# A change to a kernel

A Trainium2 kernel in raw Bass. Each change is traced through the code before it is run; then its result is given, and at the end why.

## The inputs

The reference program's inputs, by name, type and shape:

~~~text
x: float32 [3125, 128]
src: int32 [100000]
dst: int32 [100000]
edge_attr_32: float32 [100000, 32]
edge_type_8: int32 [100000]
edge_weight: float32 [100000]
L0_gnn_weight: float32 [128, 128]
L0_gnn_bias: float32 [128]
L0_gnn_bn_gamma: float32 [128]
L0_gnn_bn_beta: float32 [128]
L1_gnn_weight: float32 [8, 128, 128]
L2_gnn_att: float32 [8, 32]
L3_gnn_Wq: float32 [128, 128]
L3_gnn_bq: float32 [128]
L3_gnn_Wk: float32 [128, 128]
L3_gnn_bk: float32 [128]
L3_gnn_Wv: float32 [128, 128]
L3_gnn_bv: float32 [128]
L3_gnn_We: float32 [32, 8]
L3_gnn_be: float32 [8]
L3_gnn_Wo: float32 [128, 128]
L3_gnn_bo: float32 [128]
~~~

## The kernel

This version passes the check below. Parts that the changes do not touch are left out, as marked.

~~~python
import concourse.bass as bass
from concourse import mybir
from contextlib import ExitStack
F32 = mybir.dt.float32
BF16 = mybir.dt.bfloat16
I32 = mybir.dt.int32
ALU = mybir.AluOpType
ACT = mybir.ActivationFunctionType
AXX = mybir.AxisListType.X
ENG = mybir.EngineType
P = 128
N = 3125
F = 128
E = 100000
# ... lines 15 to 17 left out
HD = F // HEADS
NB = -(-N // P)
# ... lines 20 to 22 left out
EP = 125
EP16 = 112
EC = E // EP
REC = 16
# ... lines 27 to 29 left out
BODY = 16
QUAD = 4
HALF = 8
T = -(-(E // P + 1 + NB) // BODY) * BODY
# ... lines 34 to 41 left out
ATT_ROUNDS = EC // ATT // ATT_STEPS
GROUPS = P * EC // P
MG_T = E // P
TC = -(-T // P)
LATE_TURNS = (4, 5, 0, 1, 2, 3, 6)
MSG = F + 1
NQ = T // QUAD
NH = T // HALF
T_FULL = -(-(E // P + 1 + NB - 1) // HALF) * HALF
NQ_FULL = T_FULL // QUAD
T_REAL = -(-E // P) + NB - 1
NH_FULL = T_FULL // HALF
RING = 6
SPAN = RING * HALF
QUADS = SPAN // QUAD
# ... lines 57 to 62 left out
ROUNDS = T // SPAN
CHUNKS = SPAN // BODY
SETS = -(-BODIES // QUAD)
N_BASES = BODIES * (QUAD + 1)
REL_BUFS = 7
SIDE = tuple(range(32, T_REAL - 24, 60))
# ... lines 69 to 74 stand in the diff
HALVES_B = -(-((E - P_CUT * EC) // P + NB) // HALF)
TM_A, TM_B = HALVES_A * HALF, HALVES_B * HALF
TM = TM_A + TM_B
NQ_A = -(-(P_CUT * EC // P + NB) // QUAD)
NQ_B = NQ_FULL - NQ_A
# ... lines 80 to 82 left out
ORDER = [q for a in range(NQ_A) for q in ([a] if a % 4 < 3 or a // 4 >= NQ_B else [a, NQ_A + a // 4])]
# ... lines 84 to 86 left out
GAT_PARTS = tuple(slice(QUAD * i, QUAD * i + QUAD) for i in range(FOURS - 2)) + (slice(QUAD * (FOURS - 2), NB),)
# ... lines 88 to 96 left out
PLACES = P * TM
assert LAST_Q * QUAD + QUAD - 1 >= E // P + QUAD - 1
assert P_CUT * EC % P == 0 and HALVES_A % 2 == 0 and sorted(ORDER) == list(range(NQ_FULL)) and B_COL >= BODIES * 5
assert EP * EC == E and EC % (2 * ATT * ATT_BUFS) == 0 and NB % 2 == 1 and T * REC * 4 <= 56 * 1024
assert SPAN * 2 * F + QUAD * F + 2 * QUAD * HEADS <= T * REC and SPAN * (F + 1) + AHEAD * HALF + (TURNED + HOTS) * QUAD * F + STAGES * QUAD * (F + 1) <= T * REC and ROUNDS * SPAN == T and RING % 2 == RING % AHEAD == 0
assert BODY * HEADS == P and CHUNKS == 3
def gnn(nc, a, out):
    ctx = ExitStack()
    with ctx:
        def sb(name, shape, dt=F32):
            return ctx.enter_context(nc.sbuf_tensor(name, shape, dt))
        def sem(name):
            return ctx.enter_context(nc.semaphore(name))
        def dram(name, shape, dt=F32):
            return nc.dram_tensor(name, shape, dt, kind="Internal").ap()
        rec = dram("rec", [P * EC, REC])
        rec2 = dram("rec2", [P * EC, REC])
        msgs_all = dram("msgs", [2 * PLACES, MSG])
        msgs = msgs_all[0:PLACES, :]
        turned_all = dram("turned_all", [NQ_FULL, P, QUAD * P])
        late_msgs = dram("late_msgs", [NQ_B, P, QUAD * MSG])
        side_all = dram("side_all", [len(SIDE), P], I32)
# ... lines 119 to 131 left out
        idx_a = sb("idx_a", [P, T + BODY], I32)
        idx_b = sb("idx_b", [P, T + BODY], I32)
        idx_ring = sb("idx_ring", [P, SPAN], I32)
        side_rows = sb("side_rows", [len(SIDE), P], I32)
# ... lines 136 to 180 left out
        bn = sb("bn", [P, 4, F])
# ... lines 182 to 198 left out
        msg_ring = work[:, 0:SPAN * MSG].rearrange("p (s w) -> p s w", w=MSG)
# ... lines 200 to 255 left out
        beside = bn[:, :, :].rearrange("p (s a) f -> p s (a f)", s=2)
# ... lines 257 to 268 left out
        place = onehot[:, :, :, :].rearrange("p a b c -> p (a b c)")[:, EC:2 * EC]
        flat_acc = acc[:, :, :].rearrange("p b f -> p (b f)")
        hits = hit, key_i.bitcast(F32), flat_acc[:, 0:EC]
        ranks = [psA[:, 4 * i:4 * i + 4, :].rearrange("p a b -> p (a b)")[:, 0:EC] for i in range(2)]
        unused = [hits[0], hits[1], flat_acc[:, 0:EC], flat_acc[:, 3 * T:3 * T + EC]]
        base_ps = psA[:, 2:4, :].rearrange("p a (b c) -> p (a b) c", c=P)
        ident = ident_w[:, HEADS:HEADS + P]
        place_i = acc[:, :, :].rearrange("p b f -> p (b f)")[:, 0:EC].bitcast(I32)
        sort_rec = acc[:, :, :].rearrange("p b f -> p (b f)")[:, EC:EC + HALF * REC].rearrange(
# ... lines 278 to 285 left out
        place_t2 = idx_a[:, 0:T]
        def bc(ap, n):
            return ap.rearrange("p (k o) -> p k o", o=1).to_broadcast([ap.shape[0], ap.shape[1], n])
        def rep(ap, n):
            return ap.rearrange("p (o k) -> p o k", o=1).to_broadcast([ap.shape[0], n, ap.shape[1]])
        def blocks_of(engine, row, first, n, top=NB):
            _, regs = nc.values_load_multi_w_load_instructions(
                maps[row:row + 1, bass.ds(first, n)], engines=[engine], min_val=0, max_val=top,
                skip_runtime_bounds_check_because="the tile map points to blocks 0 to NB")
# ... lines 295 to 302 left out
        row_zero = sem("row_zero")
# ... lines 304 to 328 left out
        gap_out = sem("gap_out")
        tail_out = sem("tail_out")
        group_in = [sem(f"group_in{i}") for i in range(TC)]
# ... lines 332 to 339 stand in the diff
        oht_rdy = sem("oht_rdy")
        got = sem("got")
        pool_turns = sem("pool_turns")
        quad_rdy = sem("quad_rdy")
# ... lines 344 to 390 left out
        bn_var = sem("bn_var")
        bn_sd = sem("bn_sd")
# ... lines 393 to 398 stand in the diff
        at_agg = {"0b": 0, "1": TM, "2": TM + T_FULL, "3": TM + 2 * T_FULL}
        at_added = {"2": 2 * HALF, "3": T_FULL + 4 * HALF}
        at_quad = {"2": NQ_A, "3": NQ_A + NQ_FULL}
        at_got = {"2": NQ_FULL, "3": 2 * NQ_FULL}
        at_oh = {"0a": 0, "0b": NQ_FULL, "1": NQ_FULL + TM // HALF, "2": 2 * NQ_FULL + TM // HALF,
                 "3": 3 * NQ_FULL + TM // HALF}
        put_turned = [len(range(i, NQ_FULL, TURNED)) if i < TURNED else 0 for i in range(RING)]
        seq_in = [put_turned[i] + len(range(i, TM // HALF, RING)) for i in range(RING)]
        oht_turns = [len(range(i, NQ_FULL, OHT)) for i in range(OHT)]
        quad_turns = [len(range(k, NQ_FULL, QUADS)) for k in range(QUADS)]
        def landed(n, q):
# ... lines 410 to 416 stand in the diff
        at_scaled = {"2": 0, "3": 2 * (BODIES - 1)}
        squares_at = {"bn": 0}
        tab_late = [len(range(i, NQ_B, TABS)) for i in range(TABS)]
        tab_1 = [len(range(i, NB, TABS)) + tab_late[i] for i in range(TABS)]
        tab_2 = [k + (i < len(GAT_STORES)) for i, k in enumerate(tab_1)]
        tab_at = {1: tab_1, 2: tab_2, 3: [k + (i < len(KV_PARTS)) for i, k in enumerate(tab_2)]}
        def attr_rounds(engine, start, stop, first, second, steps=range(ATT_STEPS)):
            def round_(g):
                for i in steps:
                    first(g, i)
# ... lines 427 to 437 left out
        at_blk = [sum(rows_by_act[:n]) for n in range(4)]
        at_rdy = [sum(k < NB for k in rows_by_act[:n]) for n in range(5)]
        ln_parts = [1, len(REL_PARTS), len(GAT_PARTS), 1]
        at_ln = [sum(ln_parts[:n]) for n in range(4)]
# ... lines 442 to 468 left out
        def late_wait(engine, q):
            engine.wait_ge(tab_out[(q - NQ_A) % TABS], 16 * ((q - NQ_A) // TABS + 1))
        def halves_due(q):
            return HALVES_A * max(q - NQ_A - SUM_LAG, 0) // NQ_B
        def quad_made(engine, q):
            if q < NQ_A:
                engine.wait_ge(quad_rdy, q + 1)
            else:
                engine.wait_ge(stage_rdy, q - NQ_A + 1)
# ... lines 478 to 482 left out
        def _(sp):
            def edge_rows(dst, name, done):
                for rows in (slice(0, EP16), slice(EP16, EP)):
                    sp.dma_start(dst[rows, :], a[name].rearrange("(p c) -> p c", c=EC)[rows, :]).then_inc(done, 16)
# ... lines 487 to 490 left out
            with nc.allow_non_contiguous_dma("one element of each partition's successor"):
                sp.dma_start(nxt[0:EP - 1, 0:1], a["dst"].rearrange("(p c) -> p c", c=EC)[1:EP, 0:1])\
# ... lines 493 to 495 left out
            attr_d = a["edge_attr_32"].rearrange("(p c) f -> p c f", c=EC)
            for i in range(ATT_BUFS):
                sp.dma_start(attr[0:EP, i, :, :], attr_d[:, i * ATT:(i + 1) * ATT, :]).then_inc(attr_in[i], 16)
            with sp.Fori(0, EC // ATT // ATT_BUFS - 1) as g:
                for i in range(ATT_BUFS):
                    sp.wait_ge(attr_t, g * ATT_BUFS + (i + 1))
                    sp.dma_start(attr[0:EP, i, :, :],
                                 attr_d[:, bass.ds(g * (ATT_BUFS * ATT) + (i + ATT_BUFS) * ATT, ATT), :])\
                        .then_inc(attr_in[i], 16)
            sp.wait_ge(recs_set, 1)
            sp.dma_start(rec.rearrange("(p c) w -> p (c w)", c=EC), work[:, 0:EC * REC]).then_inc(rec_out, 16)
            sp.wait_ge(rec_out, 16)
            sp.wait_ge(flag_set, 1)
            unsorted = sp.value_load(flag[0:1, 0:1], min_val=0, max_val=1)
            with sp.If(unsorted):
                sp.wait_ge(so_pass, 1)
                sp.dma_start(work[:, 0:EC * REC], rec2.rearrange("(p c) w -> p (c w)", c=EC)).then_inc(so_in, 16)
                sp.wait_ge(so_pass, 2)
# ... lines 514 to 526 stand in the diff
                m = int(n)
                width = ring.shape[2]
                rows = ()
                for q in range(NQ_FULL):
# ... lines 531 to 536 left out
                    i, k = divmod(q - SIDE_FROM, SIDE_STEPS)
                    if 0 <= i < len(SIDE_ATT):
                        if k == 0 and i >= 2:
                            sp.wait_ge(beside_out[i % 2], 16 * (at[i % 2] + i // 2))
                        if k % 2 == 0:
                            _, rows = nc.values_load_multi_w_load_instructions(
                                side_rows[i:i + 1, SIDE_ROWS * k:SIDE_ROWS * (k + 2)], engines=[ENG.SP], min_val=0,
                                max_val=NB * P - 1,
                                skip_runtime_bounds_check_because="the indices point to rows of the table")
                        for j in range(SIDE_ROWS):
                            row = SIDE_ROWS * k + j
                            sp.dma_start(beside[row:row + 1, i % 2, 0:width],
                                         table[bass.ds(rows[SIDE_ROWS * (k % 2) + j], 1), :]).then_inc(beside_in[i % 2], 16)
                    if 0 <= i - 1 < len(SIDE_ATT) and k == 0:
                        t = SIDE_ATT[i - 1]
                        sp.wait_ge(beside_in[(i - 1) % 2], 16 * P * (at[(i - 1) % 2] + (i - 1) // 2 + 1))
                        if t // QUAD >= QUADS:
                            sp.wait_ge(agg, at_agg[n] + QUAD * (t // QUAD + 1) - SPAN)
                        sp.dma_start(ring[:, t % SPAN, :], beside[:, (i - 1) % 2, 0:width])\
                            .then_inc(beside_out[(i - 1) % 2], 16)
# ... lines 557 to 563 stand in the diff
                if q >= NQ_A:
                    j = q - NQ_A
                    sp.wait_ge(stage_rdy, j + 1)
                    sp.dma_start(late_msgs[j], stage[:, j % STAGES, :, :].rearrange("p s w -> p (s w)"))\
                        .then_inc(stage_out[j % STAGES], 16)
            for i in range(TURNED):
# ... lines 570 to 586 stand in the diff
                sp.dma_start(rel_table.rearrange("(n r) f -> n (r f)", r=NREL)[b * P:(b + 1) * P, :],
                             rel_stage[:, b % TABS, :]).then_inc(tab_out[b % TABS], 16)
            for i in range(TABS):
                sp.wait_ge(tab_out[i], 16 * tab_at[1][i])
            for i, t in enumerate(SIDE):
                if t // QUAD >= QUADS:
                    sp.wait_ge(agg, at_agg["1"] + QUAD * (t // QUAD + 1) - SPAN)
                for g in range(0, P, BODY):
                    _, rows = nc.values_load_multi_w_load_instructions(
                        side_rows[i:i + 1, g:g + BODY], engines=[ENG.SP], min_val=0, max_val=NB * P * NREL - 1,
                        skip_runtime_bounds_check_because="the indices point to rows of the table")
# ... lines 598 to 604 stand in the diff
                    .then_inc(tab_out[i], 16)
            load_turned("2", gat_table, gat_ring)
            b0 = 0
            for i, k in enumerate(KV_PARTS):
# ... lines 609 to 623 left out
        def _(pool):
# ... lines 625 to 640 left out
                                    base=HD - 1, pattern=[[HD, HEADS]], channel_multiplier=-1)\
                .then_inc(iota_set, 1)
            nc.gpsimd.memset(bn[:, :, :], 0.0).then_inc(row_zero, 1)
            pool.wait_ge(work_free, 1)
            pool.wait_ge(h_t, NB)
            nc.gpsimd.memset(recs[:, :, POS_ + 1:REC], 0.0).then_inc(work_zero, 1)
            pool.wait_ge(row_zero, 1)
            pool.wait_ge(gap_set, 1)
            for b in range(2 * NB):
                nc.gpsimd.indirect_dma_start(
                    msgs, bass.IndirectOffsetOnAxis(ap=gap_i[:, 0, b:b + 1], axis=0),
                    bn[:, :, :].rearrange("p a f -> p (a f)")[:, 0:MSG], None,
                    bounds_check=PLACES - 1, oob_is_err=False).then_inc(gap_out, 16)
            pool.wait_ge(flag_set, 1)
            unsorted = pool.value_load(flag[0:1, 0:1], min_val=0, max_val=1)
            with pool.If(unsorted):
                pool.wait_ge(rec_out, 16)
                for n, target in enumerate((rec2, rec)):
                    pool.wait_ge(so_place, n + 1)
                    c0, s0 = n * 2 * (EC // HALF), n * 16 * HALF * (EC // HALF)
                    with pool.Fori(0, EC // HALF) as g:
                        nc.gpsimd.tensor_copy(sort_rec, recs[:, bass.ds(g * HALF, HALF), :]).then_inc(so_copy, 1)
                        nc.gpsimd.tensor_copy(idx_ring[:, 0:HALF], place_i[:, bass.ds(g * HALF, HALF)])\
                            .then_inc(so_copy, 1)
                        pool.wait_ge(so_copy, g * 2 + (c0 + 2))
                        pool.sem_inc(pool_turns, 1)
                        for j in range(HALF):
                            nc.gpsimd.indirect_dma_start(
                                target, bass.IndirectOffsetOnAxis(ap=idx_ring[:, j:j + 1], axis=0),
                                sort_rec[:, j, :], None, bounds_check=P * EC - 1, oob_is_err=False)\
                                .then_inc(so_sent, 16)
                        pool.wait_ge(so_sent, g * (16 * HALF) + (s0 + 16 * HALF))
                    pool.sem_inc(so_pass, 1)
            with pool.Else():
                pool.sem_inc(reload_ok, 1)
            pool.wait_ge(rec_out, 16)
            pool.wait_ge(map_set, 1)
            for c in range(TC):
                k = min(P, T - c * P)
                nc.gpsimd.indirect_dma_start(
                    group_rows[c][0:k, :], None, rec.rearrange("(g e) w -> g (e w)", e=P),
# ... lines 682 to 690 stand in the diff
                    pool.wait_ge(quad_rdy, q + 1)
                else:
                    late_wait(pool, q)
# ... lines 694 to 704 stand in the diff
            for i in range(TABS):
                pool.wait_ge(tab_out[i], 16 * tab_at[1][i])
            for q in range(NQ_FULL):
                if q >= QUADS:
                    pool.wait_ge(agg, at_agg["1"] + QUAD * (q + 1) - SPAN)
                for t in range(QUAD * q, min(QUAD * (q + 1), T_REAL)):
# ... lines 711 to 717 stand in the diff
                    nc.gpsimd.memset(acc[:, :, :], 0.0).then_inc(added, 2 * HALF)
                for i in range(TABS):
                    pool.wait_ge(tab_out[i], 16 * tab_at[n][i])
                for q in range(NQ_FULL):
                    if q >= QUADS:
                        pool.wait_ge(agg, at_agg[f"{n}"] + QUAD * (q + 1) - SPAN)
                    for t in range(QUAD * q, min(QUAD * (q + 1), T_REAL)):
# ... lines 725 to 731 stand in the diff
                .then_inc(x_in, 16)
            act.wait_ge(pads_set, 2)
            for rows in (slice(0, NLAST16), slice(NLAST16, NLAST)):
                act.dma_start(X[rows, NB - 1, :], a["x"][(NB - 1) * P:N, :][rows, :]).then_inc(x_in, 16)
# ... lines 736 to 741 left out
            def load_consts():
                load(w_rel[:], a["L1_gnn_weight"].rearrange("r i o -> i r o"))
                for i, n in enumerate(("Wq", "Wk", "Wv")):
                    load(wqkv[:, i, :], a["L3_gnn_" + n])
                load(wo[:], a["L3_gnn_Wo"])
                for i, n in enumerate(("L0_gnn_bias", "L0_gnn_bn_gamma", "L0_gnn_bn_beta",
# ... lines 748 to 762 left out
            def part_rows(n, i, bs, to):
# ... lines 764 to 766 left out
                return [lambda b=b: nc.scalar.activation(to(b), X[:, b, :], ACT.Relu, bias=col[:, 6, b:b + 1],
# ... lines 768 to 778 left out
            def soft_out(n, ex):
                ph = f"{n}"
                def apart(q):
                    if q >= QUADS:
                        act.wait_ge(agg, at_agg[ph] + QUAD * (q + 1 - QUADS))
                    for t in range(QUAD * q, QUAD * q + QUAD):
                        ins = nc.scalar.activation(span_oh[:, q % QUADS, t % QUAD, :], iota[:, :], ACT.Abs,
                                                   bias=dst_local[:, t:t + 1], scale=-1.0)
                    ins.then_inc(apart_rdy, 1)
                def together(q):
                    act.wait_ge(apart_rdy, (n - 1) * NQ_FULL + q + 1)
                    nc.scalar.activation(span_oh[:, q % QUADS, :, :], span_oh[:, q % QUADS, :, :], ACT.Relu,
                                         bias=ones[:, 0:1], scale=-1.0).then_inc(oh_rdy, 1)
                def body(i, k, q, linking):
                    done = at_chunk[ph] + i
# ... lines 794 to 802 left out
                    if k == 1 and i > 1 and 4 * (i - 2) + 2 < NQ_FULL:
                        act.wait_ge(ex_rdy, done - 1)
                        act.wait_ge(ends_rdy, min(done, at_chunk[ph] + BODIES))
# ... lines 806 to 816 left out
                    together(q)
                steps(body)
            std(1)
# ... lines 820 to 825 stand in the diff
                    transpose_out(0, b + 1)
                act.wait_ge(h_mm, b + 1)
                nc.scalar.activation(nodes[:, b, :], pout(b)[:, 0:F], ACT.Copy).then_inc(h_out, 1)
# ... lines 829 to 835 left out
            def biases_out(g, i):
                act.wait_ge(attr_mm, g * ATT_STEPS + (i + 1))
                nc.scalar.activation(recs[0:EP, bass.ds(g * (ATT_STEPS * ATT) + i * ATT, ATT), EE_:EE_ + HEADS],
# ... lines 839 to 853 left out
            for q in range(NQ_A, NQ_FULL):
                j, k = q - NQ_A, QUAD * (q % QUADS)
# ... lines 856 to 862 stand in the diff
            act.wait_ge(bn_var, 1)
            nc.scalar.activation(bn[:, 2, :], bn[:, 1, :], ACT.Sqrt).then_inc(bn_sd, 1)
            part_starts = [p.start for p in REL_PARTS]
            held = {"rows": []}
            def norm_next():
                if not held["rows"] and part_starts:
                    i = len(REL_PARTS) - len(part_starts)
                    part_starts.pop(0)
                    held["rows"] = part_rows(1, i, REL_PARTS[i], lambda b: H[:, b, :])
                if held["rows"]:
                    held["rows"].pop(0)()
# ... lines 874 to 920 left out
            for i, bs in enumerate(GAT_PARTS):
                for row in part_rows(2, i, bs, lambda b: acc[:, b, 0:F]):
                    row()
# ... lines 924 to 940 left out
        def _(pe):
# ... lines 942 to 984 left out
            def soft_pass(n, rows, width, sum_rows):
                ph = f"{n}"
                def fetch(q, blocks):
                    r = q % OHT
                    pe.wait_ge(msg_in[r], 16 * (seq_in[r] + (n - 2) * oht_turns[r] + q // OHT + 1))
                    pe.wait_ge(quad_rdy, at_quad[ph] + q - 1)
# ... lines 991 to 999 left out
                def sum_quad(q, places):
                    at = sum_set(q)
                    pe.wait_ge(added, at_added[ph] + QUAD * max(q - 1, 0))
                    zero_sums(at, True)
                    pe.wait_ge(oh_rdy, at_oh[ph] + q + 1)
# ... lines 1005 to 1011 left out
                def turn_scores(i, q):
                    pe.wait_ge(quad_rdy, at_quad[ph] + min(q, NQ_FULL))
                    pe.wait_ge(diff_rdy, at_chunk[ph] + i - 1)
                    nc.tensor.transpose(turn_bank[:, 0:P], sc_ring[:, (i - 1) % CHUNKS, :], ident).then_inc(sc_turned, 1)
                def turn_ends(i):
                    pe.wait_ge(ends_rdy, at_chunk[ph] + i)
                    pe.wait_ge(rescale_turned, at_chunk[ph] + i - 1)
# ... lines 1019 to 1021 left out
                def spread_carries(i):
                    pe.wait_ge(carry_rdy, at_chunk[ph] + i)
# ... lines 1024 to 1027 left out
                def turn_shifts(i):
                    pe.wait_ge(diff_rdy, at_chunk[ph] + i)
                    nc.tensor.transpose(link_bank[:, 64:64 + P], seg_a, ident).then_inc(diff_turned, 1)
                def turn_rescale(i):
                    pe.wait_ge(rescale_rdy, at_chunk[ph] + i)
                    pe.wait_ge(ex_rdy, at_chunk[ph] + i)
# ... lines 1034 to 1119 left out
            for s, (c, w) in enumerate(turns):
# ... lines 1121 to 1125 left out
                rows = group_rows[c].rearrange("p (e w) -> p e w", w=REC)
# ... lines 1127 to 1141 left out
            for i, q in enumerate(ORDER):
                if q >= NQ_A:
                    blocks = blocks_of(ENG.PE, 0, QUAD * q, QUAD)
                else:
                    if q % QUAD == 0:
                        regs = blocks_of(ENG.PE, 0, q * QUAD, BODY)
# ... lines 1148 to 1153 left out
                for j in range(QUAD):
                    ins = nc.tensor.matmul(ps_got[i % DEEP][:, j, :], onehot_tq[:, i % TURNED, j, :],
                                           nodes[:, bass.ds(blocks[j], 1), :], start=True, stop=True)
                ins.then_inc(got, 1)
            pe.wait_ge(stage_rdy, NQ_B)
            pe.wait_ge(quad_rdy, NQ_A)
            zero_blocks(True)
            for h in range(TM // HALF):
                if h % 2 == 0:
                    blocks = blocks_of(ENG.PE, 32, HALF * h, BODY) if h < HALVES_A else \
                        blocks_of(ENG.PE, 96, B_COL + HALF * (h - HALVES_A), BODY)
                pe.wait_ge(oh_rdy, at_oh["0b"] + h + 1)
                pe.wait_ge(msg_in[h % RING], 16 * (put_turned[h % RING] + h // RING + 1))
                for j in range(HALF):
                    ins = nc.tensor.matmul(block_sums[:, bass.ds(blocks[HALF * (h % 2) + j], 1), :],
# ... lines 1169 to 1173 left out
            for i, src in enumerate((H, H2)):
# ... lines 1175 to 1182 left out
                nc.tensor.matmul(psG[:, 1, 0, :], ones[:], bn[:, 1 + i, :], start=False, stop=True).then_inc(bn_mm, 1)
# ... lines 1184 to 1191 left out
            def spread_ends(i):
                row, half = (0, 0, P - 1, P - 1, 0)[i], slice((i % 2) * (T // 2), (i % 2 + 1) * (T // 2))
# ... lines 1194 to 1196 left out
                nc.tensor.matmul(spare_bank[0:HEADS, 0:what.shape[1]], ident[:, row:row + 1].to_broadcast([P, HEADS]), what,
# ... lines 1198 to 1201 left out
            for q in range(NQ_FULL):
                if q % QUAD == 0:
                    blocks = blocks_of(ENG.PE, 0, QUAD * q, BODY)
                    if 0 <= q - SET_AT < 4 * SETS:
                        turn_ids((q - SET_AT) // 4)
# ... lines 1207 to 1213 stand in the diff
                for j in range(QUAD):
                    ins = nc.tensor.matmul(block_sums[:, bass.ds(blocks[QUAD * (q % QUAD) + j], 1), :],
                                           rel_oh[:, q % REL_BUFS, j, :], row_ring[:, (QUAD * q + j) % SPAN, :],
# ... lines 1217 to 1232 left out
            soft_pass(2, lambda r: s_dst[:, bass.ds(r, 1), :], HEADS, lambda s: gat_ring[:, s, :])
            node_products(3, [wqkv[:, :, :]])
            soft_pass(3, lambda r: nodes[:, bass.ds(r, 1), :], F, lambda s: kv_ring[:, s, F - HEADS:2 * F])
            node_products(4, [wo[:]])
        @block.vector
        def _(dve):
# ... lines 1239 to 1272 left out
            def soft_pass(n, f0, weights, score):
                ph, d0 = f"{n}", (F if f0 == 0 else 0)
                def segments(ch):
                    dve.wait_ge(sc_turned, ch + (at_chunk[ph] + 1))
# ... lines 1277 to 1283 left out
                def carries(ch):
                    dve.wait_ge(ends_mm, ch + (at_chunk[ph] + 1))
# ... lines 1286 to 1299 left out
                def shifts(ch):
                    dve.wait_ge(carry_mm, ch + (at_chunk[ph] + 1))
# ... lines 1302 to 1318 left out
                def rescales(ch):
                    dve.wait_ge(rescale_exp, ch + (at_chunk[ph] + 1))
# ... lines 1321 to 1326 left out
                def scale_first(ch, block):
                    dve.wait_ge(rescale_turned, ch + (at_chunk[ph] + 1))
                    dve.wait_ge(added, ch * BODY + at_added[ph])
                    by = link_bank[:, 192:192 + HEADS]
                    rows = acc[:, bass.ds(block, 1), f0:f0 + F].rearrange("p o (h d) -> p (o h) d", d=HD)
                    V.tensor_tensor(rows, rows, bc(by, HD), ALU.mult).then_inc(scaled, 1)
                    den = acc[:, bass.ds(block, 1), d0:d0 + HEADS]
                    V.tensor_tensor(den, den, by.rearrange("p (o h) -> p o h", o=1), ALU.mult).then_inc(scaled, 1)
                def add_quad(q, base):
                    dve.wait_ge(agg, q * QUAD + (at_agg[ph] + QUAD))
                    dve.wait_ge(added, q * QUAD + at_added[ph])
                    at = acc[:, bass.ds(base, QUAD), :]
                    V.tensor_tensor(at, at, sum_sets[:, sum_set(q):sum_set(q) + QUAD, 0:F + HEADS], ALU.add)\
                        .then_inc(added, QUAD)
                def weigh(i, k, q):
                    if 0 <= q - 8 < NQ_FULL:
                        dve.wait_ge(ex_rdy, at_chunk[ph] + i - 1)
                        rows, ex = weights(QUAD * ((q - 8) % QUADS))
# ... lines 1345 to 1347 left out
                        rows = rows.rearrange("p s (h d) -> p s h d", d=HD)
                        V.tensor_tensor(rows, rows, ex.rearrange("p s (h o) -> p s h o", o=1)
                                        .to_broadcast([P, QUAD, HEADS, HD]), ALU.mult).then_inc(wgt_rdy, 1)
                held = {}
                def body(i, k, q, linking):
                    if k:
                        weigh(i, k, q)
                    if 0 <= q - 9 < NQ_FULL:
                        if k == 1:
                            held["bases"] = blocks_of(ENG.DVE, 96, (i - 2) * (QUAD + 1), QUAD, NBX - QUAD)
                            if i > 2:
                                dve.wait_ge(scaled, at_scaled[ph] + 2 * (i - 2))
                        add_quad(q - 9, held["bases"][(k - 1) % 4])
                    if k == 0 and i > 2:
                        scale_first(i - 2, blocks_of(ENG.DVE, 96, (i - 3) * (QUAD + 1) + QUAD, 1)[0])
                    if k == 0:
# ... lines 1364 to 1370 stand in the diff
                        score(q, sc_ring[:, i % CHUNKS, QUAD * HEADS * k:QUAD * HEADS * (k + 1)])
                    if linking:
# ... lines 1373 to 1376 left out
                dve.wait_ge(added, at_added[ph] + T_FULL)
# ... lines 1378 to 1409 left out
            V.memset(idx_a[:, T:T + BODY], 0)
            V.memset(idx_b[:, T:T + BODY], 0)
# ... lines 1412 to 1418 left out
            V.tensor_scalar(phase[:, 0:1], node_no_i[:], P_CUT, None, ALU.is_lt)
            V.tensor_scalar(phase[:, 1:2], node_no_i[:], P_CUT, None, ALU.is_ge)
# ... lines 1421 to 1427 left out
            V.tensor_tensor(hit[:, 0:EC - 1], dst_i[:, 0:EC - 1], dst_i[:, 1:EC], ALU.is_gt)
            V.tensor_tensor(vio[:, 1:2], dst_i[:, EC - 1:EC], nxt[:, 0:1], ALU.is_gt)
            drain()
            V.tensor_reduce(vio[:, 0:1], hit[:, 0:EC - 1], AXX, ALU.add)
# ... lines 1432 to 1511 left out
            V.tensor_scalar(gap_i[:, 0, :], gap[:, 0, :], float(PLACES), None, ALU.add).then_inc(gap_set, 1)
# ... lines 1513 to 1531 left out
            dve.wait_ge(bias_put, EC // ATT)
# ... lines 1533 to 1569 left out
            for m in range(3):
# ... lines 1571 to 1602 left out
                if m == 1:
                    continue
# ... lines 1605 to 1614 left out
            V.tensor_scalar(vio[:, 1:2], node_no[:], float(T), float(PLACES), ALU.mult, ALU.add)
# ... lines 1616 to 1629 left out
            V.scalar_tensor_tensor(idx_b[:, 0:T], map_rhs, float(NREL), fields[:, 2, :], ALU.mult, ALU.add)
# ... lines 1631 to 1638 left out
            V.scalar_tensor_tensor(fields[:, 0, :], fields[:, 0, :], float(TM), fields[:, 4, :], ALU.mult, ALU.add)
# ... lines 1640 to 1645 left out
            V.tensor_tensor(idx_a[:, 0:T], fields[:, 0, :], tile_no, ALU.add).then_inc(tiles_set, 1)
            def hot_deep(i):
# ... lines 1648 to 1650 left out
                V.tensor_tensor(onehot_q[:, i % HOTS, :, :], rep(iota[:, :], QUAD),
# ... lines 1652 to 1655 left out
            for i, q in enumerate(ORDER):
                if i + HOTS - 1 < NQ_FULL:
                    hot_deep(i + HOTS - 1)
                dve.wait_ge(got, i + 1)
# ... lines 1660 to 1666 stand in the diff
                    if j >= STAGES:
                        dve.wait_ge(stage_out[j % STAGES], 16 * (j // STAGES))
                V.tensor_tensor(to[:, :, 0:F], ps_got[i % DEEP],
                                bc(weight[:, QUAD * q:QUAD * q + QUAD], F), ALU.mult)
                V.tensor_copy(to[:, :, F], src_f[:, QUAD * q:QUAD * q + QUAD]).then_inc(made, 1)
            dve.wait_ge(tr_done, NQ_FULL)
            def prepare(h):
# ... lines 1674 to 1681 left out
                V.tensor_tensor(onehot[:, b, :, :], rep(iota[:, :], HALF), bc(local, P), ALU.is_equal).then_inc(oh_rdy, 1)
# ... lines 1683 to 1686 left out
            for h in range(AHEAD, TM // HALF):
# ... lines 1688 to 1690 left out
            V.tensor_scalar(idx_a[:, 0:T], src_f, float(NB * P - 1), None, ALU.min)
            for i in range(2):
                bs = nodes_part(i)
                dve.wait_ge(sums_done, i + 1)
                V.tensor_tensor(H[:, bs, :], block_sums[:, bs, :], rep(vecs[:, 0, :], bs.stop - bs.start), ALU.add)\
                    .then_inc(bn_in, 1)
            def fold(src, to):
                V.tensor_reduce(to, src[:, late.start:NB - 1, :].rearrange("p b f -> p f b"), AXX, ALU.add)\
                    .then_inc(bn_in, 1)
            drain()
            fold(H, bn[:, 1, :])
            dve.wait_ge(bn_mm, 1)
            V.tensor_scalar(bn[:, 0, :], psG[:, 1, 0, :], 1.0 / N, None, ALU.mult)
            drain()
            for i in range(2):
                bs = nodes_part(i)
                V.tensor_tensor(H[:, bs, :], H[:, bs, :], rep(bn[:, 0, :], bs.stop - bs.start), ALU.subtract)\
                    .then_inc(centred, 1)
            dve.wait_ge(squared, 2)
            fold(H2, bn[:, 2, :])
            dve.wait_ge(bn_mm, 2)
            V.tensor_scalar(bn[:, 1, :], psG[:, 1, 0, :], 1.0 / N, LN_EPS, ALU.mult, ALU.add).then_inc(bn_var, 1)
            dve.wait_ge(bn_sd, 1)
            V.reciprocal(bn[:, 3, :], bn[:, 2, :])
            drain()
            V.tensor_tensor(bn[:, 3, :], bn[:, 3, :], vecs[:, 1, :], ALU.mult)
# ... lines 1717 to 1722 left out
            for i, bs in enumerate(REL_PARTS):
                n = bs.stop - bs.start
                mid = bs.start + n // 2
                V.tensor_tensor(H[:, bs, :], H[:, bs, :], rep(bn[:, 3, :], n), ALU.mult)
# ... lines 1727 to 1793 left out
            for i in range(5):
                to = ids_row[i // 2][:, (i % 2) * (T // 2):(i % 2 + 1) * (T // 2)] if i < 4 else first_local
                dve.wait_ge(tile_ends, i + 1)
                V.tensor_copy(to, spare_bank[0:HEADS, 0:to.shape[1]]).then_inc(ends_copied, 1)
# ... lines 1798 to 1819 left out
            def gat_score(q, to):
# ... lines 1821 to 1825 left out
                V.scalar_tensor_tensor(to, raws[:, q % 2, :], 0.2, raws[:, q % 2, :], ALU.mult, ALU.max)\
                    .then_inc(quad_rdy, 1)
# ... lines 1828 to 1840 left out
            def kv_score(q, to):
# ... lines 1842 to 1847 left out
                V.scalar_tensor_tensor(to, raw, float(HD) ** -0.5, scores[:, QUAD * HEADS * q:QUAD * HEADS * (q + 1)],
                                       ALU.mult, ALU.add).then_inc(quad_rdy, 1)
# ... lines 1850 to 1870 left out
~~~

## The check

Each version is built for the chip and then run in the instruction-level simulator with its race detector on. The run must end, and the outputs must be finite and agree with the reference within bounds. A version can fail by a data race, a semaphore race, a deadlock, NaN or inf, wrong values, a read of memory that it has not written, or a refusal by the build. The simulator fills memory that was never written with NaN and refuses most reads of bytes that still belong to an earlier tile. The race detector takes semaphore waits and drains, with what follows from them, as order. Queue order serves between TensorE's matmuls and transposes, except in the row-tile case below; on another engine it does not order a compute instruction's write after an earlier compute instruction's read, whatever the distance. It also counts as data races, when nothing orders them, two engines on one PSUM bank and 32-partition quadrant, reads included; two matmuls from different row tiles of one tiling mode into one bank and quadrant; and two Pool instructions in which different Q7 cores both read or both write the same 16 partitions, the cores being counted from each operand's start partition. A wait on an engine's compute instruction covers its earlier compute instructions. Most reads of SBUF or PSUM bytes last written under another tensor's name are refused, padding included.

## Change 1, to the kernel above

~~~diff
--- before.py
+++ after.py
@@ -69,6 +69,8 @@
 SIDE_FROM, SIDE_STEPS = 5, 16
 SIDE_ROWS = P // SIDE_STEPS
 SIDE_ATT = tuple(QUAD * (SIDE_FROM + SIDE_STEPS * (i + 1) + 1) + QUAD - 1 for i in range(11))
+SIDE_L0_FROM, SIDE_L0_LAG = 12, 4
+SIDE_L0 = tuple(QUAD * (SIDE_L0_FROM - SIDE_L0_LAG + SIDE_STEPS * i) + QUAD - 1 for i in range(9))
 OHT = 4
 P_CUT = 100
 HALVES_A = -(-(P_CUT * EC // P + NB - 1) // HALF)
@@ -332,8 +334,7 @@
         group_t = sem("group_t")
         field_copy = [sem(f"field_copy{i}") for i in range(2)]
         tiles_set = sem("tiles_set")
-        quad_out = [sem(f"quad_out{i}") for i in range(QUADS)]
-        quad_in = [sem(f"quad_in{i}") for i in range(QUADS)]
+        quad_dma = [sem(f"quad_dma{i}") for i in range(QUADS)]
         msg_in = [sem(f"msg_in{i}") for i in range(RING)]
         oh_rdy = sem("oh_rdy")
         tr_done = sem("tr_done")
@@ -393,6 +394,8 @@
         out_done = sem("out_done")
         side_idx = sem("side_idx")
         side_in = [sem(f"side_in{i}") for i in range(4)]
+        apart_in = [sem(f"apart_in{i}") for i in range(2)]
+        apart_out = [sem(f"apart_out{i}") for i in range(2)]
         beside_in = [sem(f"beside_in{i}") for i in range(2)]
         beside_out = [sem(f"beside_out{i}") for i in range(2)]
         block = ctx.enter_context(nc.Block())
@@ -410,7 +413,8 @@
             k = q % QUADS
             rows = [[min(QUAD, T_REAL - QUAD * r) - sum(t // QUAD == r for t in beside_tiles)
                      for r in range(k, NQ_FULL, QUADS)] for beside_tiles in (SIDE, SIDE_ATT, SIDE_ATT)]
-            return 16 * (sum(sum(r) for r in rows[:n]) + sum(rows[n][:q // QUADS + 1]))
+            sent = sum(min(QUAD, T_REAL - QUAD * r) for r in range(k, NQ_FULL, QUADS))
+            return 16 * (sent + sum(sum(r) for r in rows[:n]) + sum(rows[n][:q // QUADS + 1]))
         at_in = {"1": 0, "2": 1, "3": 2}
         at_beside = {"2": (0, 0), "3": tuple(len(range(k, len(SIDE_ATT), 2)) for k in range(2))}
         at_chunk = {"2": 0, "3": BODIES}
@@ -514,13 +518,18 @@
             with sp.Else():
                 sp.nop()
             msgs_p = msgs.rearrange("(p t) w -> p (t w)", t=TM)
-            def side_indices(idx, tiles, n):
+            def side_store(idx, tiles):
                 k = len(tiles)
                 with nc.allow_non_contiguous_dma("one index of each partition, for the rows of a tile"):
                     sp.dma_start(side_all[0:k, :].rearrange("i p -> p i"), idx[:, tiles[0]:tiles[-1] + 1:tiles[1] - tiles[0]])\
                         .then_inc(side_idx, 16)
+            def side_load(tiles, n):
+                k = len(tiles)
                 sp.wait_ge(side_idx, 32 * n + 16)
                 sp.dma_start(side_rows[0:k, :], side_all[0:k, :]).then_inc(side_idx, 16)
+            def side_indices(idx, tiles, n):
+                side_store(idx, tiles)
+                side_load(tiles, n)
                 sp.wait_ge(side_idx, 32 * n + 32)
             def load_turned(n, table, ring):
                 at = at_beside[n]
@@ -557,7 +566,41 @@
             def load_half(first, h):
                 sp.dma_start(msg_seq[:, h, :, :].rearrange("p s w -> p (s w)"),
                              msgs_p[:, bass.ds(first * MSG, HALF * MSG)]).then_inc(msg_in[h], 16)
+            def scatter_beside(a):
+                i, k = divmod(a - SIDE_L0_FROM, SIDE_STEPS)
+                if k == 0 and 0 <= i < len(SIDE_L0):
+                    q = a - SIDE_L0_LAG
+                    sp.wait_ge(quad_rdy, q + 1)
+                    if i >= 2:
+                        sp.wait_ge(apart_out[i % 2], 16 * P * (i // 2))
+                    sp.dma_start(beside[:, i % 2, 0:MSG], msg_ring[:, SIDE_L0[i] % SPAN, :]).then_inc(apart_in[i % 2], 16)
+                i, k = divmod(a - SIDE_L0_FROM - 1, SIDE_STEPS)
+                if 0 <= i < len(SIDE_L0):
+                    if k == 0:
+                        sp.wait_ge(apart_in[i % 2], 16 * (i // 2 + 1))
+                        sp.sem_inc(quad_dma[SIDE_L0[i] // QUAD % QUADS], 16)
+                    if k % 2 == 0:
+                        _, side_regs["rows"] = nc.values_load_multi_w_load_instructions(
+                            side_rows[i:i + 1, SIDE_ROWS * k:SIDE_ROWS * (k + 2)], engines=[ENG.SP], min_val=0,
+                            max_val=2 * PLACES - 1,
+                            skip_runtime_bounds_check_because="the indices point to rows of the messages")
+                    for j in range(SIDE_ROWS):
+                        row = SIDE_ROWS * k + j
+                        sp.dma_start(msgs_all[bass.ds(side_regs["rows"][SIDE_ROWS * (k % 2) + j], 1), :],
+                                     beside[row:row + 1, i % 2, 0:MSG]).then_inc(apart_out[i % 2], 16)
+            side_regs = {}
             for i, q in enumerate(ORDER):
+                if i == 1:
+                    sp.wait_ge(tiles_set, 1)
+                    sp.wait_ge(gap_out, 16 * 2 * NB)
+                    sp.wait_ge(tail_out, 32)
+                    side_store(idx_a, SIDE_L0)
+                if i == 4:
+                    side_load(SIDE_L0, 0)
+                if i == 7:
+                    sp.wait_ge(side_idx, 32)
+                if q < NQ_A:
+                    scatter_beside(q)
                 sp.wait_ge(oht_rdy, i + 1)
                 sp.dma_start(turned_all[q], onehot_tq[:, i % TURNED, :, :].rearrange("p q c -> p (q c)"))\
                     .then_inc(msg_in[i % TURNED], 16)
@@ -570,17 +613,19 @@
                 sp.wait_ge(msg_in[i], 16 * put_turned[i])
             for i in range(STAGES):
                 sp.wait_ge(stage_out[i], 16 * len(range(i, NQ_B, STAGES)))
+            for i in range(2):
+                sp.wait_ge(apart_out[i], 16 * P * len(range(i, len(SIDE_L0), 2)))
             sp.wait_ge(quad_rdy, NQ_A)
             sp.wait_ge(reload_ok, 1)
             for k in range(QUADS):
-                sp.wait_ge(quad_out[k], 16 * QUAD * len(range(k, NQ_A, QUADS)))
+                sp.wait_ge(quad_dma[k], 16 * QUAD * len(range(k, NQ_A, QUADS)))
             for h in range(TM // HALF):
                 if h >= RING:
                     sp.wait_ge(agg, at_agg["0b"] + (h - RING + 1) * HALF)
                 if h == HALVES_A:
                     sp.wait_ge(msgs_done, 1)
                 load_half(h * HALF, h % RING)
-            side_indices(idx_b, SIDE, 0)
+            side_indices(idx_b, SIDE, 1)
             for b in range(NB):
                 sp.wait_ge(h_out, NB + b + 1)
                 sp.wait_ge(h_out_act, b + 1)
@@ -598,7 +643,7 @@
                     for j in range(BODY):
                         sp.dma_start(row_ring[g + j:g + j + 1, t % SPAN, :], rel_table[bass.ds(rows[j], 1), :])\
                             .then_inc(side_in[i % 4], 16)
-            side_indices(idx_a, SIDE_ATT, 1)
+            side_indices(idx_a, SIDE_ATT, 2)
             for i, bs in enumerate(GAT_STORES):
                 sp.wait_ge(h_out, 2 * NB + bs.stop)
                 sp.dma_start(gat_table.rearrange("(b p) w -> p b w", p=P)[:, bs, :], acc[:, bs, :])\
@@ -682,9 +727,6 @@
                     bass.IndirectOffsetOnAxis(ap=group_i[0:k, c:c + 1], axis=0),
                     bounds_check=GROUPS - 1, oob_is_err=False).then_inc(group_in[c], 16)
             pool.wait_ge(gap_out, 16 * 2 * NB)
-            for first, top in ((P_CUT * EC // P, TM_A), (TM_A + (E - P_CUT * EC) // P, TM)):
-                pool.dma_start(msgs.rearrange("(p t) w -> p t w", t=TM)[:, first:top, :],
-                               rep(bn[:, :, :].rearrange("p a f -> p (a f)")[:, 0:MSG], top - first)).then_inc(tail_out, 16)
             pool.wait_ge(tail_out, 32)
             for q in range(NQ_FULL):
                 if q < NQ_A:
@@ -694,11 +736,13 @@
                     if halves_due(q):
                         pool.wait_ge(agg, at_agg["0b"] + HALF * halves_due(q))
                 for t in range(QUAD * q, min(QUAD * (q + 1), T_REAL)):
+                    if t in SIDE_L0:
+                        continue
                     nc.gpsimd.indirect_dma_start(
                         msgs_all, bass.IndirectOffsetOnAxis(ap=idx_a[:, t:t + 1], axis=0),
-                        msg_ring[:, t % SPAN, :], None).then_inc(quad_out[q % QUADS], 16)
+                        msg_ring[:, t % SPAN, :], None).then_inc(quad_dma[q % QUADS], 16)
             for k in range(QUADS):
-                pool.wait_ge(quad_out[k], 16 * sum(min(QUAD, T_REAL - QUAD * r) for r in range(k, NQ_FULL, QUADS)))
+                pool.wait_ge(quad_dma[k], 16 * sum(min(QUAD, T_REAL - QUAD * r) for r in range(k, NQ_FULL, QUADS)))
             pool.sem_inc(msgs_done, 1)
             pool.sem_inc(reload_ok, 1)
             pool.wait_ge(bn_in, 1)
@@ -711,7 +755,7 @@
                     if t not in SIDE:
                         nc.gpsimd.indirect_dma_start(
                             row_ring[:, t % SPAN, :], None, rel_table,
-                            bass.IndirectOffsetOnAxis(ap=idx_b[:, t:t + 1], axis=0)).then_inc(quad_in[q % QUADS], 16)
+                            bass.IndirectOffsetOnAxis(ap=idx_b[:, t:t + 1], axis=0)).then_inc(quad_dma[q % QUADS], 16)
             for n, table, ring in ((2, gat_table, gat_ring), (3, kv_table, kv_ring)):
                 if n == 3:
                     pool.wait_ge(acc_used, 1)
@@ -725,7 +769,7 @@
                         if t not in SIDE_ATT:
                             nc.gpsimd.indirect_dma_start(
                                 ring[:, t % SPAN, :], None, table,
-                                bass.IndirectOffsetOnAxis(ap=idx_a[:, t:t + 1], axis=0)).then_inc(quad_in[q % QUADS], 16)
+                                bass.IndirectOffsetOnAxis(ap=idx_a[:, t:t + 1], axis=0)).then_inc(quad_dma[q % QUADS], 16)
         @block.scalar
         def _(act):
             act.dma_start(X[:, 0:NB - 1, :], a["x"][0:(NB - 1) * P, :].rearrange("(b p) f -> p b f", p=P))\
@@ -820,6 +864,10 @@
             for b in early:
                 norm(0, b)
             load_consts()
+            act.wait_ge(row_zero, 1)
+            for first, top in ((P_CUT * EC // P, TM_A), (TM_A + (E - P_CUT * EC) // P, TM)):
+                act.dma_start(msgs.rearrange("(p t) w -> p t w", t=TM)[:, first:top, :],
+                              rep(bn[:, :, :].rearrange("p a f -> p (a f)")[:, 0:MSG], top - first)).then_inc(tail_out, 16)
             transpose_out(0, 0)
             for b in range(NB):
                 if b + 1 < NB:
@@ -856,7 +904,7 @@
                 act.wait_ge(stage_out[j % STAGES], 16 * (j // STAGES + 1))
                 if j >= TABS:
                     act.wait_ge(tab_out[j % TABS], 16 * (j // TABS))
-                act.wait_ge(quad_out[q % QUADS], 16 * QUAD * (q // QUADS))
+                act.wait_ge(quad_dma[q % QUADS], 16 * QUAD * (q // QUADS))
                 act.dma_start(msg_ring[:, k:k + QUAD, :].rearrange("p s w -> p (s w)"), late_msgs[j])\
                     .then_inc(tab_out[j % TABS], 16)
             squares(squares_at["bn"])
@@ -1207,7 +1255,7 @@
                     if 0 <= q - END_AT < 20:
                         spread_ends((q - END_AT) // 4)
                 pe.wait_ge(oh_rdy, at_oh["1"] + q + 1)
-                pe.wait_ge(quad_in[q % QUADS], landed(0, q))
+                pe.wait_ge(quad_dma[q % QUADS], landed(0, q))
                 for i, t in enumerate(SIDE):
                     if t // QUAD == q:
                         pe.wait_ge(side_in[i % 4], 16 * P * (i // 4 + 1))
@@ -1364,7 +1412,7 @@
                         weigh(i, k, q)
                     if q < NQ_FULL:
                         dve.wait_ge(got, at_got[ph] + q + 1)
-                        dve.wait_ge(quad_in[q % QUADS], landed(at_in[ph], q))
+                        dve.wait_ge(quad_dma[q % QUADS], landed(at_in[ph], q))
                         for j, t in enumerate(SIDE_ATT):
                             if t // QUAD == q:
                                 dve.wait_ge(beside_out[j % 2], 16 * (at_beside[ph][j % 2] + j // 2 + 1))
@@ -1660,7 +1708,7 @@
                 if q < NQ_A:
                     to, made = msg_ring[:, QUAD * (q % QUADS):QUAD * (q % QUADS) + QUAD, :], quad_rdy
                     if q >= QUADS:
-                        dve.wait_ge(quad_out[q % QUADS], 16 * QUAD * (q // QUADS))
+                        dve.wait_ge(quad_dma[q % QUADS], 16 * QUAD * (q // QUADS))
                 else:
                     j = q - NQ_A
                     to, made = stage[:, j % STAGES, :, :], stage_rdy
~~~

### Trace

1. The diff in order.
 - Constants `SIDE_L0_FROM`, `SIDE_L0_LAG` and `SIDE_L0` (9 tiles) are new.
 - `quad_out` and `quad_in` merge into `quad_dma[QUADS]`. `apart_in` and `apart_out` are new.
 - `landed` gains the offset `sent`.
 - `side_indices` splits into `side_store` and `side_load`, and its later calls get n = 1 and 2.
 - `scatter_beside` on SP copies a tile of `msg_ring` into `beside` (memory of `bn`), sends its rows to `msgs_all`, and adds 16 to `quad_dma`.
 - The SP loop over `ORDER` gains waits on `tiles_set`, `gap_out`, `tail_out`, and later waits on `apart_out`.
 - The two tail DMAs into `msgs` leave Pool for ACT, behind `row_zero`.
 - Pool skips the `SIDE_L0` tiles. PE, DVE, ACT and Pool use the merged name.

2. Numbers: EC=800, NB=25, `T_REAL`=806, `NQ_FULL`=202, `NQ_A`=163, `NQ_B`=39, QUADS=12. HALVES_A=82 gives TM_A=656. HALVES_B=23 gives TM_B=184, so TM=840 and PLACES=107520. `SIDE_L0` is 35, 99, ..., 547, in quads 8, 24, ..., 136. All nine quads are below 163.

3. `scatter_beside`, first trip: at a=12 SP waits `quad_rdy` 9 and copies tile 35 to `beside[:, 0]`. At a=13 it waits `apart_in[0]` 16 and adds 16 to `quad_dma[8]`. Rows go out 8 per step over a=13 to 28, 128 in all. At a=44 (i=2) the wait is `apart_out[0]` >= 2048, exactly tile 35's rows. Last trip: the copy is at a=140 and the rows at a=141 to 156, inside 0 to 162. Counts close.

4. Can SP hang at `quad_rdy` 9? Index of a=12 in `ORDER` is 15 and quad 8 is index 10, whose turned tile was stored earlier. DVE needs the substitute increment of slot 8 only at quad 20, while SP gives it at a=13. For i=1, SP at a=28 needs quad 24, which needs quad 12's four tiles, all Pool's. Tile 99 is acknowledged at a=29, before quad 36 needs it. No cycle.

5. Can other increments meet a wait on `quad_dma`? Slot 8 for quad 20 needs 64: three Pool DMAs plus SP's 16. Pool's quad 20 waits for `quad_rdy` 21, which follows that wait. Late quads reach Pool through `late_wait`, after ACT's wait on `quad_dma`. In layer 1 `landed` adds all tiles of the slot; quad 201 contributes 806-804=2. Pool has waited for these totals before any gather. Every target is a sum of all increments released so far.

6. `side_idx`: store 16, load 32, waited at i=7 before the first value load at a=13. The later calls wait 48, 64 and then 80, 96. `side_rows` has 13 rows for 9 tiles, and the slice 35:548:64 has 9 columns. DVE's later overwrite of `idx_a` follows the aggregation, whose first `msg_in` load SP issues after `side_idx` 32. The order holds subject to lines 1688 to 1690, left out.

7. `beside` is `bn`, which also holds the zero row read by the gap and tail DMAs. SP waits `gap_out` 800 and `tail_out` 32 at i=1, before its first write at a=12. The later `bn` statistics follow SP's `apart_out` waits and the aggregation. A slot holds 256 floats, against MSG=129. Width and reuse are sound.

8. The new row DMAs write `msgs_all` after both zeroing groups, and `load_half` starts after both `apart_out` totals: five tiles give 10240 and four give 8192. Dump indices reach 107520+127*816+815=211967, below 215040. Bounds hold.

9. The moved tail DMAs: ACT issues them after `row_zero` alone. Rectangle one is t=625 to 655 for every p; rectangle two is t=812 to 839. The removed Pool lines stood after `pool.wait_ge(gap_out, 16 * 2 * NB)`, so the gap writes had landed first. Now that wait orders nothing for ACT.

10. Do Pool's gap writes wait for the tail instead? Before them Pool waits `work_free`, `h_t` NB, `row_zero` and `gap_set`. Even if `h_t` follows ACT's later transposes, that shows only that the tail DMAs were issued. The Trainium skill's DMA page states that only the full completion semaphore shows that data landed, and that nothing orders DMAs across engines. `tail_out` is waited on, in the printed lines, only by Pool after the gaps and by SP. The two groups are unordered.

11. Do their rows meet? Phase A holds 80000 edges, 625 full tiles, plus up to 24 tiles of padding at block ends. Its last used tile has index at least 625 as soon as padding has added a tile, and that tile's unfilled rows are holes. The gap loop has 2*NB columns, one per block and phase by its count, so that last block's hole falls at t in 625 to 649, inside rectangle one. In phase B, 20000 edges make 156.25 tiles, so its last tile is at or past 656+156=812, inside rectangle two. The exact `gap` formula is in left-out lines 1432 to 1511; only an exclusion of the last block would separate them.

12. Would the detector see it, both values being zero? Equal values do not order two writes. The passing code loads phase A halves while Pool still scatters late quads into `msgs_all`, and its dump rows are unique per partition and tile, which fits a comparison of actual rows. An overlap by rows would be reported.

13. Deadlock from the ACT move: it needs only Pool's early `memset` of `bn`. SP's waits at i=1 need only work issued before the quads. This closes.

14. The values would stay right, since both writers put zero and all real scatters wait for both. The merged semaphore and the SP scatter hold. The forecast is a write-write race in DRAM between ACT's tail DMAs and Pool's gap DMAs on `msgs`, with the remaining doubt resting on the unseen gap formula.

Verdict before the run: it fails with a data race (chance of passing: 32 in 100).

### Result

The version failed with a data race.

~~~text
RaceCondition: Single-core race (core 0)
WRITE(msgs) without proper synchronization with prior op WRITE(msgs) that updates tail_out to 16, but this WRITE only waited on tail_out >= 0. Both are SDMA packets (numbered per (queue, engine) ring, over the whole run, in the order their producers registered them): prior is packets on HWDGE queue of Activation (qActDynamicHW) engines 0,1,2,3,4,5,6,7,8,9,10,11,12,13,14,15 (#37 on engine 0); current is packet #23 on SWDGE queue 0 (qPoolDynamic) engine 0: different DMA queues, and nothing but a waited semaphore orders packets across queues. Remedy: wait the earlier DMA's semaphore before issuin [cut]
Prior Instruction I-52489 : ACT DMACopy wait:S[row_zero]>=1 out=[dt.float32@msgs_set+80625:[[108360, 128], [129, 31], [1, 129]]] in=[dt.float32@bn_set:[[512, 128], [0, 31], [1, 129]]] queue=qActDynamicHW mode=Copy oob_is_err=True cce_op=AluOpType.bypass single_packet=False ant_dge_precooked=True  update:S[tail_out]+=16
Current Instruction I-41807 :  PL DMACopy out=[dt.float32@msgs_set:[[129, 107520], [1, 129]]] in=[dt.float32@bn_set:[[512, 128], [1, 129]], dt.int32@gap_i_set+23:[[150, 128], [1, 1]], R[Pool_val_107519_41805]] queue=qPoolDynamic mode=Copy oob_is_err=False cce_op=AluOpType.bypass single_packet=False ant_dge_precooked=False  update:S[gap_out]+=16
~~~

## Trying a fix

Steps 9 to 11 found it. I-52489 is ACT's first tail DMA: offset 80625 is 625 * 129, 31 tiles wide. I-41807 is Pool's gap DMA for column 23, which waited `tail_out` >= 0. Pool must wait `tail_out` 32 first; ACT waiting for `gap_out` would likely deadlock through `h_t`.

~~~diff
--- before.py
+++ after.py
@@ -692,4 +692,5 @@
             pool.wait_ge(row_zero, 1)
             pool.wait_ge(gap_set, 1)
+            pool.wait_ge(tail_out, 32)
             for b in range(2 * NB):
                 nc.gpsimd.indirect_dma_start(
~~~

Both tail DMAs add 16 each, so 32 means that both rectangles have landed before any gap DMA is issued. ACT's tail DMAs need `row_zero`, which Pool gives before its waits for `work_free` and `h_t`, so the new wait should close no cycle. The remaining risk is a fault that this race hid, in SP's new copies through `beside` or in the merged `quad_dma` counts; the trace's sums for both hold. Chance of passing: 80 in 100.

The patched version stopped with an error in the simulator.

~~~text
RuntimeError: Attempt to update semaphore #158 quad_dma8 but it's being used by a software dma
~~~

### A second try, on top of the first

The first fault is gone; another that it hid now shows. The simulator refuses an update of `quad_dma8`, a semaphore that a software DMA uses. Pool's scatters, issued from Pool and therefore software DMAs, raise `quad_dma[8]` from quad 8 on. At a=13 SP adds 16 to it by `sp.sem_inc(quad_dma[SIDE_L0[i] // QUAD % QUADS], 16)`, for tile 35. The nine side quads fall on slots 8, 0 and 4, so the same line would fail there too. A repair must leave `quad_dma` to Pool's DMAs alone, with every count on it lowered by the skipped tiles, and show DVE by another semaphore that SP's copy has read its slot. `apart_in` already marks that read. DVE needs it only at the quad twelve after a side quad; ACT, Pool and SP follow DVE's rewrite through later scatters.

~~~diff
--- before.py
+++ after.py
@@ -410,10 +410,12 @@
         oht_turns = [len(range(i, NQ_FULL, OHT)) for i in range(OHT)]
         quad_turns = [len(range(k, NQ_FULL, QUADS)) for k in range(QUADS)]
+        def pool_sent(k, stop):
+            return 16 * sum(min(QUAD, T_REAL - QUAD * r) - sum(t // QUAD == r for t in SIDE_L0)
+                            for r in range(k, stop, QUADS))
         def landed(n, q):
             k = q % QUADS
             rows = [[min(QUAD, T_REAL - QUAD * r) - sum(t // QUAD == r for t in beside_tiles)
                      for r in range(k, NQ_FULL, QUADS)] for beside_tiles in (SIDE, SIDE_ATT, SIDE_ATT)]
-            sent = sum(min(QUAD, T_REAL - QUAD * r) for r in range(k, NQ_FULL, QUADS))
-            return 16 * (sent + sum(sum(r) for r in rows[:n]) + sum(rows[n][:q // QUADS + 1]))
+            return pool_sent(k, NQ_FULL) + 16 * (sum(sum(r) for r in rows[:n]) + sum(rows[n][:q // QUADS + 1]))
         at_in = {"1": 0, "2": 1, "3": 2}
         at_beside = {"2": (0, 0), "3": tuple(len(range(k, len(SIDE_ATT), 2)) for k in range(2))}
@@ -579,5 +581,4 @@
                     if k == 0:
                         sp.wait_ge(apart_in[i % 2], 16 * (i // 2 + 1))
-                        sp.sem_inc(quad_dma[SIDE_L0[i] // QUAD % QUADS], 16)
                     if k % 2 == 0:
                         _, side_regs["rows"] = nc.values_load_multi_w_load_instructions(
@@ -619,5 +620,5 @@
             sp.wait_ge(reload_ok, 1)
             for k in range(QUADS):
-                sp.wait_ge(quad_dma[k], 16 * QUAD * len(range(k, NQ_A, QUADS)))
+                sp.wait_ge(quad_dma[k], pool_sent(k, NQ_A))
             for h in range(TM // HALF):
                 if h >= RING:
@@ -744,5 +745,5 @@
                         msg_ring[:, t % SPAN, :], None).then_inc(quad_dma[q % QUADS], 16)
             for k in range(QUADS):
-                pool.wait_ge(quad_dma[k], 16 * sum(min(QUAD, T_REAL - QUAD * r) for r in range(k, NQ_FULL, QUADS)))
+                pool.wait_ge(quad_dma[k], pool_sent(k, NQ_FULL))
             pool.sem_inc(msgs_done, 1)
             pool.sem_inc(reload_ok, 1)
@@ -906,5 +907,5 @@
                 if j >= TABS:
                     act.wait_ge(tab_out[j % TABS], 16 * (j // TABS))
-                act.wait_ge(quad_dma[q % QUADS], 16 * QUAD * (q // QUADS))
+                act.wait_ge(quad_dma[q % QUADS], pool_sent(q % QUADS, q))
                 act.dma_start(msg_ring[:, k:k + QUAD, :].rearrange("p s w -> p (s w)"), late_msgs[j])\
                     .then_inc(tab_out[j % TABS], 16)
@@ -1710,5 +1711,8 @@
                     to, made = msg_ring[:, QUAD * (q % QUADS):QUAD * (q % QUADS) + QUAD, :], quad_rdy
                     if q >= QUADS:
-                        dve.wait_ge(quad_dma[q % QUADS], 16 * QUAD * (q // QUADS))
+                        dve.wait_ge(quad_dma[q % QUADS], pool_sent(q % QUADS, q))
+                        for side, t in enumerate(SIDE_L0):
+                            if t // QUAD == q - QUADS:
+                                dve.wait_ge(apart_in[side % 2], 16 * (side // 2 + 1))
                 else:
                     j = q - NQ_A
~~~

Only Pool's DMAs now raise `quad_dma`. At quad 20 DVE waits for 48 from Pool and for `apart_in[0]` 16, from the copy that SP issues at a=12. The next copy on that semaphore follows SP's own wait, so the DVE wait has no semaphore race. The last side quad, 136, is covered at quad 148, before the late quads. The new risk is a miscount in a slot or a further fault in the row DMAs, which the simulator has not been shown to finish. Chance of passing: 77 in 100.

The patched version passed the check.

The run confirms the patched version for the check (not run on a chip), the two patches only together. It cures both faults and gives up overlap of gap and tail DMAs and SP's increment on `quad_dma`. Pool's later `tail_out` wait is now redundant. The `h_t` deadlock was a guess at left-out lines. "before the late quads" is false for DVE: `ORDER` mixes them in; ACT's copies into `msg_ring` follow quad 148.

## Why change 1 failed

Only a waited semaphore orders ACT's tail DMAs before Pool's gap DMAs, which are on different queues: the race message says so, and the Trainium skill's DMA page agrees. Before the change, Pool's `gap_out` wait stood in front of the tails.

Second rule, from the simulator's error: a semaphore that a software DMA uses may not be updated by SP's `sem_inc`. Before the change, the printed increments of `quad_out` were all Pool's DMAs.

On a chip the first pair does no harm: both writers copy zeros from `bn`, and SP's and Pool's real scatters wait for both (by the code, not run).

On a chip. Only the checker objects to this; by the code and the pages no harm to the result on a chip follows (not run).

The trace in hindsight. The forecast of the race was right, by the true cause. Steps 9 and 10 decided it.

Step 14 is false in "The merged semaphore and the SP scatter hold": the first try's run refused an update of `quad_dma8`. Steps 4 and 5 counted SP's 16 rightly but did not ask whether SP may add it to a semaphore that Pool's DMAs use. The race had hidden this. Step 5 is also false in "Every target is a sum of all increments released so far", for SP's wait after the loop: its target counts only the quads below `NQ_A`, and with sorted input Pool may by then have issued late scatters on the same slots. That is no semaphore race, because a slot's late scatters follow ACT's wait for the increments that SP's target counts.

Step 11 is false in "the last block's hole falls at t in 625 to 649": 625 full tiles plus at most 24 of padding are 649 tiles, so the last index is at most 648. The overlap stands. Its reading of the columns as block and phase was a guess over the left-out `gap` formula. The message settles that an overlap is reported, at column 23. On step 11's own reading that is not the last block, so its claim that only an exclusion of the last block would separate the writes is false too.

Step 6 leaned on left-out lines.

To carry over. When DMAs move to another engine's queue, list every wait that stood before them in the old place, and check each other DMA whose bytes may overlap theirs, where at least one of the two writes, for a semaphore wait in one direction. For the check this holds even when both write the same zeros. When a semaphore gains an increment, check also which kind of instruction already raises it: right counts are not enough if a software DMA uses it.
